# Cross-engine ordering of the shared transpose and projection PSUM bank in the memory stage

A Trainium2 kernel in raw Bass, reviewed for correctness before it was run.

## The reference

~~~python
import numpy as np
import jax
import jax.numpy as jnp
def _softmax(x, axis=-1):
    return jax.nn.softmax(x, axis=axis)
def _gelu(x):
    return jax.nn.gelu(x, approximate=True)
def _silu(x):
    return jax.nn.silu(x)
def _sigmoid(x):
    return jax.nn.sigmoid(x)
def _layernorm(x, axis=-1, eps=1e-05):
    m = jnp.mean(x, axis=axis, keepdims=True)
    v = jnp.var(x, axis=axis, keepdims=True)
    return (x - m) / jnp.sqrt(v + eps)
def _scatter_add(tgt, idx, src, axis=0):
    return tgt.at[idx].add(src)
def _segment_sum(src, seg, n):
    return jax.ops.segment_sum(src, seg, n)
kernel_name = 'mk_hybrid_d1_jaxref_r8_6f90a3'
def setup_inputs(seed: int=0):
    np.random.seed(seed)
    _w = jnp.asarray
    def _L0_attn_a_setup():
        import math
        import jax, jax.numpy as jnp
        import numpy as np
        N_EMBD = 128
        N_HEAD = 16
        B, T = (2, 256)
        def _heads(t):
            b, s, d = t.shape
            return t.reshape(b, s, N_HEAD, d // N_HEAD).transpose(0, 2, 1, 3)
        key = jax.random.key(seed)
        ks = jax.random.split(key, 7)
        D = N_EMBD
        s = 0.02
        return {'x': jax.random.normal(ks[0], (B, T, D), dtype=jnp.float32), 'w_attn': jax.random.normal(ks[1], (2 * D, D), dtype=jnp.float32) * s, 'b_attn': jnp.zeros((2 * D,), dtype=jnp.float32), 'w_k2': jax.random.normal(ks[2], (D, D), dtype=jnp.float32) * s, 'b_k2': jnp.zeros((D,), dtype=jnp.float32), 'w_proj': jax.random.normal(ks[3], (D, D), dtype=jnp.float32) * s, 'b_proj': jnp.zeros((D,), dtype=jnp.float32)}
    _L0_attn_a_in = _L0_attn_a_setup()
    def _L0_attn_b_setup():
        import jax, jax.numpy as jnp
        import numpy as np
        from jax import lax
        D_MODEL, D_STATE, D_CONV, D_INNER, DT_RANK = (128, 16, 4, 256, 64)
        B_SZ, SEQ = (2, 128)
        def silu(v):
            return v * jax.nn.sigmoid(v)
        def _mamba_fwd(x, W_in, conv_w, conv_b, W_x, W_dt, b_dt, A_log, D, W_out):
            b, l, _ = x.shape
            xz = x @ W_in
            x_e, z = jnp.split(xz, 2, axis=-1)
            xc = lax.conv_general_dilated(x_e.transpose(0, 2, 1), conv_w, window_strides=(1,), padding=[(D_CONV - 1, 0)], dimension_numbers=('NCH', 'OIH', 'NCH'), feature_group_count=D_INNER)
            xc = (xc + conv_b[None, :, None]).transpose(0, 2, 1)
            xc = silu(xc)
            x_dbl = xc @ W_x
            delta_r = x_dbl[..., :DT_RANK]
            Bmat = x_dbl[..., DT_RANK:DT_RANK + D_STATE]
            Cmat = x_dbl[..., DT_RANK + D_STATE:]
            delta = jax.nn.softplus(delta_r @ W_dt + b_dt)
            A = -jnp.exp(A_log)
            deltaA = jnp.exp(delta[..., None] * A[None, None])
            deltaB_x = delta[..., None] * Bmat[:, :, None, :] * xc[..., None]
            def combine(left, right):
                a_l, b_l = left
                a_r, b_r = right
                return (a_r * a_l, a_r * b_l + b_r)
            _, H = lax.associative_scan(combine, (deltaA, deltaB_x), axis=1)
            y = jnp.einsum('bldn,bln->bld', H, Cmat) + xc * D[None, None, :]
            y = y * silu(z)
            return y @ W_out
        key = jax.random.key(seed)
        ks = jax.random.split(key, 10)
        s = lambda fan: 1.0 / np.sqrt(fan)
        x = jax.random.normal(ks[0], (B_SZ, SEQ, D_MODEL), jnp.float32)
        W_in = jax.random.normal(ks[1], (D_MODEL, 2 * D_INNER), jnp.float32) * s(D_MODEL)
        conv_w = jax.random.normal(ks[2], (D_INNER, 1, D_CONV), jnp.float32) * s(D_CONV)
        conv_b = jax.random.normal(ks[3], (D_INNER,), jnp.float32) * 0.01
        W_x = jax.random.normal(ks[4], (D_INNER, DT_RANK + 2 * D_STATE), jnp.float32) * s(D_INNER)
        W_dt = jax.random.normal(ks[5], (DT_RANK, D_INNER), jnp.float32) * s(DT_RANK)
        b_dt = jax.random.normal(ks[6], (D_INNER,), jnp.float32) * 0.01
        A_log = jnp.log(jnp.tile(jnp.arange(1, D_STATE + 1, dtype=jnp.float32), (D_INNER, 1)))
        Dparam = jnp.ones((D_INNER,), jnp.float32)
        W_out = jax.random.normal(ks[7], (D_INNER, D_MODEL), jnp.float32) * s(D_INNER)
        return {'x': x, 'W_in': W_in, 'conv_w': conv_w, 'conv_b': conv_b, 'W_x': W_x, 'W_dt': W_dt, 'b_dt': b_dt, 'A_log': A_log, 'D': Dparam, 'W_out': W_out}
    _L0_attn_b_in = _L0_attn_b_setup()
    def _L0_ffn_setup():
        import jax, jax.numpy as jnp
        import numpy as np
        D_MODEL = 128
        HIDDEN = 256
        N_EXPERTS = 8
        TOP_K = 2
        key = jax.random.key(seed)
        ks = jax.random.split(key, 9)
        s = 0.02
        x = jax.random.normal(ks[0], (4, 256, D_MODEL), dtype=jnp.float32)
        sw1 = jax.random.normal(ks[1], (D_MODEL, HIDDEN), dtype=jnp.float32) * s
        sw2 = jax.random.normal(ks[2], (D_MODEL, HIDDEN), dtype=jnp.float32) * s
        sw3 = jax.random.normal(ks[3], (HIDDEN, D_MODEL), dtype=jnp.float32) * s
        ew1 = jax.random.normal(ks[4], (N_EXPERTS, D_MODEL, HIDDEN), dtype=jnp.float32) * s
        ew2 = jax.random.normal(ks[5], (N_EXPERTS, D_MODEL, HIDDEN), dtype=jnp.float32) * s
        ew3 = jax.random.normal(ks[6], (N_EXPERTS, HIDDEN, D_MODEL), dtype=jnp.float32) * s
        rw = jax.random.normal(ks[7], (D_MODEL, N_EXPERTS), dtype=jnp.float32) * s
        rb = jax.random.normal(ks[8], (N_EXPERTS,), dtype=jnp.float32) * s
        return {'x': x, 'sw1': sw1, 'sw2': sw2, 'sw3': sw3, 'ew1': ew1, 'ew2': ew2, 'ew3': ew3, 'rw': rw, 'rb': rb}
    _L0_ffn_in = _L0_ffn_setup()
    _d = {'L0_attn_a_x': _L0_attn_a_in['x'], 'L0_attn_a_w_attn': _L0_attn_a_in['w_attn'], 'L0_attn_a_b_attn': _L0_attn_a_in['b_attn'], 'L0_attn_a_w_k2': _L0_attn_a_in['w_k2'], 'L0_attn_a_b_k2': _L0_attn_a_in['b_k2'], 'L0_attn_a_w_proj': _L0_attn_a_in['w_proj'], 'L0_attn_a_b_proj': _L0_attn_a_in['b_proj'], 'L0_attn_b_W_in': _L0_attn_b_in['W_in'], 'L0_attn_b_conv_w': _L0_attn_b_in['conv_w'], 'L0_attn_b_conv_b': _L0_attn_b_in['conv_b'], 'L0_attn_b_W_x': _L0_attn_b_in['W_x'], 'L0_attn_b_W_dt': _L0_attn_b_in['W_dt'], 'L0_attn_b_b_dt': _L0_attn_b_in['b_dt'], 'L0_attn_b_A_log': _L0_attn_b_in['A_log'], 'L0_attn_b_D': _L0_attn_b_in['D'], 'L0_attn_b_W_out': _L0_attn_b_in['W_out'], 'L0_ffn_sw1': _L0_ffn_in['sw1'], 'L0_ffn_sw2': _L0_ffn_in['sw2'], 'L0_ffn_sw3': _L0_ffn_in['sw3'], 'L0_ffn_ew1': _L0_ffn_in['ew1'], 'L0_ffn_ew2': _L0_ffn_in['ew2'], 'L0_ffn_ew3': _L0_ffn_in['ew3'], 'L0_ffn_rw': _L0_ffn_in['rw'], 'L0_ffn_rb': _L0_ffn_in['rb']}
    _x0 = _d['L0_attn_a_x']
    _d['L0_attn_a_x'] = jax.random.normal(jax.random.fold_in(jax.random.key(seed), 1), (4, 1024, 128), dtype=_x0.dtype)
    del _x0
    return _d
def reference(L0_attn_a_x, L0_attn_a_w_attn, L0_attn_a_b_attn, L0_attn_a_w_k2, L0_attn_a_b_k2, L0_attn_a_w_proj, L0_attn_a_b_proj, L0_attn_b_W_in, L0_attn_b_conv_w, L0_attn_b_conv_b, L0_attn_b_W_x, L0_attn_b_W_dt, L0_attn_b_b_dt, L0_attn_b_A_log, L0_attn_b_D, L0_attn_b_W_out, L0_ffn_sw1, L0_ffn_sw2, L0_ffn_sw3, L0_ffn_ew1, L0_ffn_ew2, L0_ffn_ew3, L0_ffn_rw, L0_ffn_rb):
    def _L0_attn_a_ref(x, w_attn, b_attn, w_k2, b_k2, w_proj, b_proj):
        import math
        import jax, jax.numpy as jnp
        import numpy as np
        N_EMBD = 128
        N_HEAD = 16
        B, T = (2, 256)
        def _heads(t):
            b, s, d = t.shape
            return t.reshape(b, s, N_HEAD, d // N_HEAD).transpose(0, 2, 1, 3)
        b, t, d = x.shape
        hd = d // N_HEAD
        scale = 1.0 / math.sqrt(hd)
        qk = x @ w_attn.T + b_attn
        q, k = jnp.split(qk, 2, axis=-1)
        q, k, v = (_heads(q), _heads(k), _heads(x))
        scores = jnp.einsum('bhqd,bhkd->bhqk', q, k) * scale
        causal = jnp.tril(jnp.ones((t, t), dtype=bool))
        scores = jnp.where(causal, scores, -jnp.inf)
        y_ar = jnp.einsum('bhqk,bhkd->bhqd', jax.nn.softmax(scores, axis=-1), v)
        e = v[:, :, 1:, :] - y_ar[:, :, :-1, :]
        q2 = q[:, :, 1:, :]
        k2 = _heads(x[:, :-1] @ w_k2.T + b_k2)
        qa = -jax.nn.leaky_relu(-q2 * scale, negative_slope=0.02)
        ka = jax.nn.sigmoid(k2 * scale * 0.02)
        ma = jnp.einsum('bhqd,bhkd->bhqk', qa, ka)
        ma = jnp.where(jnp.tril(jnp.ones((t - 1, t - 1), dtype=bool)), ma, 0.0)
        y_ma = jnp.einsum('bhqk,bhkd->bhqd', ma, e)
        y_ma = jnp.concatenate([jnp.zeros_like(y_ma[:, :, :1, :]), y_ma], axis=2)
        def merge(z):
            return z.transpose(0, 2, 1, 3).reshape(b, t, d)
        out = merge(y_ar) @ w_proj.T + b_proj + (merge(y_ma) @ w_proj.T + b_proj)
        return out
    def _L0_attn_b_ref(x, W_in, conv_w, conv_b, W_x, W_dt, b_dt, A_log, D, W_out):
        import jax, jax.numpy as jnp
        import numpy as np
        from jax import lax
        D_MODEL, D_STATE, D_CONV, D_INNER, DT_RANK = (128, 16, 4, 256, 64)
        B_SZ, SEQ = (2, 128)
        def silu(v):
            return v * jax.nn.sigmoid(v)
        def _mamba_fwd(x, W_in, conv_w, conv_b, W_x, W_dt, b_dt, A_log, D, W_out):
            b, l, _ = x.shape
            xz = x @ W_in
            x_e, z = jnp.split(xz, 2, axis=-1)
            xc = lax.conv_general_dilated(x_e.transpose(0, 2, 1), conv_w, window_strides=(1,), padding=[(D_CONV - 1, 0)], dimension_numbers=('NCH', 'OIH', 'NCH'), feature_group_count=D_INNER)
            xc = (xc + conv_b[None, :, None]).transpose(0, 2, 1)
            xc = silu(xc)
            x_dbl = xc @ W_x
            delta_r = x_dbl[..., :DT_RANK]
            Bmat = x_dbl[..., DT_RANK:DT_RANK + D_STATE]
            Cmat = x_dbl[..., DT_RANK + D_STATE:]
            delta = jax.nn.softplus(delta_r @ W_dt + b_dt)
            A = -jnp.exp(A_log)
            deltaA = jnp.exp(delta[..., None] * A[None, None])
            deltaB_x = delta[..., None] * Bmat[:, :, None, :] * xc[..., None]
            def combine(left, right):
                a_l, b_l = left
                a_r, b_r = right
                return (a_r * a_l, a_r * b_l + b_r)
            _, H = lax.associative_scan(combine, (deltaA, deltaB_x), axis=1)
            y = jnp.einsum('bldn,bln->bld', H, Cmat) + xc * D[None, None, :]
            y = y * silu(z)
            return y @ W_out
        return _mamba_fwd(x, W_in, conv_w, conv_b, W_x, W_dt, b_dt, A_log, D, W_out)
    def _L0_ffn_ref(x, sw1, sw2, sw3, ew1, ew2, ew3, rw, rb):
        import jax, jax.numpy as jnp
        import numpy as np
        D_MODEL = 128
        HIDDEN = 256
        N_EXPERTS = 8
        TOP_K = 2
        shared = jnp.einsum('bth,hd->btd', jax.nn.silu(jnp.einsum('btd,dh->bth', x, sw1)) * jnp.einsum('btd,dh->bth', x, sw2), sw3)
        probs = jax.nn.softmax(jnp.einsum('btd,de->bte', x, rw) + rb, axis=-1)
        w, idx = jax.lax.top_k(probs, TOP_K)
        w = w / jnp.sum(w, axis=-1, keepdims=True)
        gates = jnp.sum(w[..., None] * jax.nn.one_hot(idx, N_EXPERTS, dtype=x.dtype), axis=-2)
        h = jax.nn.silu(jnp.einsum('btd,edh->beth', x, ew1)) * jnp.einsum('btd,edh->beth', x, ew2)
        eout = jnp.einsum('beth,ehd->betd', h, ew3)
        routed = jnp.einsum('betd,bte->btd', eout, gates)
        return shared + routed
    x = L0_attn_a_x
    x = x + _L0_attn_a_ref(_layernorm(x, axis=-1), L0_attn_a_w_attn, L0_attn_a_b_attn, L0_attn_a_w_k2, L0_attn_a_b_k2, L0_attn_a_w_proj, L0_attn_a_b_proj)
    x = x + _L0_ffn_ref(_layernorm(x, axis=-1), L0_ffn_sw1, L0_ffn_sw2, L0_ffn_sw3, L0_ffn_ew1, L0_ffn_ew2, L0_ffn_ew3, L0_ffn_rw, L0_ffn_rb)
    x = x + _L0_attn_b_ref(_layernorm(x, axis=-1), L0_attn_b_W_in, L0_attn_b_conv_w, L0_attn_b_conv_b, L0_attn_b_W_x, L0_attn_b_W_dt, L0_attn_b_b_dt, L0_attn_b_A_log, L0_attn_b_D, L0_attn_b_W_out)
    x = x + _L0_ffn_ref(_layernorm(x, axis=-1), L0_ffn_sw1, L0_ffn_sw2, L0_ffn_sw3, L0_ffn_ew1, L0_ffn_ew2, L0_ffn_ew3, L0_ffn_rw, L0_ffn_rb)
    return x
_drawn_inputs = setup_inputs
def setup_inputs(seed=0):
    import zlib
    import numpy as np
    out = dict(_drawn_inputs(seed))
    spreads = {'L0_attn_a_b_attn': (0.0, 0.1),
     'L0_attn_a_b_k2': (0.0, 2.0),
     'L0_attn_a_b_proj': (0.0, 0.1),
     'L0_attn_b_D': (1.0, 0.2)}
    factors = {'L0_attn_a_w_k2': 8.0,
     'L0_attn_b_conv_b': 8.0,
     'L0_attn_b_b_dt': 8.0,
     'L0_ffn_sw1': 4.683,
     'L0_ffn_sw2': 4.617,
     'L0_ffn_sw3': 4.602,
     'L0_ffn_ew1': 6.695,
     'L0_ffn_ew2': 6.652,
     'L0_ffn_ew3': 6.667,
     'L0_ffn_rw': 7.877,
     'L0_ffn_rb': 8.0}
    for name, (base, spread) in spreads.items():
        noise = np.random.default_rng([zlib.crc32(name.encode()), seed]).standard_normal(out[name].shape)
        drawn = base * np.exp(spread * noise) if base else spread * noise
        out[name] = jnp.asarray(drawn.astype(out[name].dtype))
    for name, factor in factors.items():
        out[name] = (out[name] * factor).astype(out[name].dtype)
    return out
~~~

## The kernel before

This version failed with a data race:

~~~text
PsumBankConflict: PSUM bank conflict (core 0): PE WRITE(mem_ps_p) and the earlier Activation READ(mem_ps_p) both use PSUM bank 6, partitions 0-31, and nothing orders them: the earlier instruction is Activation instruction #413 and engine PE is only synchronized with Activation instructions through #412. Two engines may not access one 2048-byte PSUM bank within the same 32-partition quadrant at the same time, reads included and whether or not their bytes overlap (here partitions 0-127 on Activation and 0-127 on PE): the bank is one single-ported RAM per partition and the hardware does not arbitrate. On trn2 the NEFF runs to completion and NRT reports TRAINIUM_NC_ERROR_TYPE_PSUM_COLLISION (NRT_EXEC_COMPLETED_WITH_ERR, code 1004), a colliding read can return corrupted data and a colliding Activation or DVE write is mostly dropped; measured for every pairing of a PE write, an Activation read or write and a DVE read or write in one block, clean across quadrants and across banks. Order the two with a semaphore wait, or put them on different banks. (neuron-cc's scheduler fences such pairs, in a pass concourse does not run; Tile serializes the accesses to each PSUM bank.)
Prior Instruction I-7389 : ACT Activation wait:S[mem_ka_turned]>=3 out=[dt.float32@mem_ka2_set:[[512, 128], [1, 512]]] in=[dt.float32@mem_ps_p_set:[[512, 128], [1, 512]], 0, 1, 0] func=ActivationFunctionType.Copy  update:S[mem_ka_ready]++1
[cut]
~~~

Parts that the change does not touch are left out, as marked.

~~~python
from contextlib import ExitStack
import concourse.bass as bass
from concourse import mybir
ALU = mybir.AluOpType
ACT = mybir.ActivationFunctionType
AX = mybir.AxisListType
F32 = mybir.dt.float32
BF16 = mybir.dt.bfloat16
I32 = mybir.dt.int32
P = 128
B, T, D = 4, 1024, 128
N = B * T
HEADS, HD = 16, 8
GH = 4
GPB = HEADS // GH
GROUPS = B * GPB
BLK = T // P
PARTS = 3
COMBOS = PARTS * PARTS
KROWS = COMBOS * HD
MROW = 96
SCALE = HD ** -0.5
EPS = 1e-5
MINUS = -1e30
UNIT = 512
UPT = UNIT // P
ds = bass.ds
class Mem:
    def __init__(self, nc, ctx, stage):
        self.nc, self.ctx, self.stage, self.sems = nc, ctx, stage, []
    def sb(self, name, shape, dt=F32):
        return self.ctx.enter_context(self.nc.sbuf_tensor(f"{self.stage}_{name}", shape, dt))
    def ps(self, name, shape, dt=F32):
        return self.ctx.enter_context(self.nc.psum_tensor(f"{self.stage}_{name}", shape, dt))
    def sem(self, name):
        self.sems.append(self.ctx.enter_context(self.nc.semaphore(f"{self.stage}_{name}")))
# ... lines 37 to 118 left out
def project(nc, dram, c, a):
    with ExitStack() as ctx:
# ... lines 121 to 146 left out
        vp_ready, xT_made, xT_ready, mm_done = (m.pair(n) for n in ("vp_ready", "xT_made", "xT_ready", "mm_done"))
        q_ready, k_ready, ka_ready, qa_ready = (m.pair(n) for n in ("q_ready", "k_ready", "ka_ready", "qa_ready"))
        part1, rest1, part2, part3 = (m.pair(n) for n in ("part1", "rest1", "part2", "part3"))
        xn_stored, vp_stored, f_stored, parts_stored = (m.pair(n) for n in ("xn_st", "vp_st", "f_st", "parts_st"))
# ... lines 151 to 155 left out
        with nc.Block() as block:
# ... lines 157 to 190 left out
            def _(dve):
# ... lines 192 to 224 left out
                def split_first(i, k):
                    dve.wait_ge(q_ready[k], i + 1)
                    nc.vector.scalar_tensor_tensor(f[k][:, 2, :], f[k][:, 0, :], 0.02, f[k][:, 0, :],
                                                   ALU.mult, ALU.min).then_inc(qa_ready[k], 1)
                    dve.wait_ge(k_ready[k], i + 1)
                    dve.wait_ge(parts_stored[k], i * 16)
# ... lines 231 to 246 left out
            def _(pe):
# ... lines 248 to 257 left out
                with pe.Fori(0, B) as i:
                    for k in range(2):
# ... lines 260 to 266 left out
                        pe.wait_ge(k_ready[1 - k], i + k)
                        pe.wait_ge(ka_ready[1 - k], i + k)
                        for j in range(3):
                            nc.tensor.matmul(psq[j][:], wT[:, j, :], xnT[k][:], start=True, stop=True).then_inc(mm_done[k], 1)
            @block.scalar
            def _(act):
# ... lines 273 to 281 left out
                def features(i, k):
# ... lines 283 to 288 left out
                    act.wait_ge(mm_done[k], i * 3 + 3)
                    nc.scalar.activation(f[k][:, 3, :], psq[2][:], ACT.Sigmoid, bias=sbias[:, 2:3], scale=SCALE * 0.02).then_inc(ka_ready[k], 1)
                def second_part(i, k):
                    act.wait_ge(rest1[k], i + 1)
                    nc.scalar.activation(parts[k][:, :, 1, :], r[k][:], ACT.Copy).then_inc(part2[k], 1)
                    act.wait_ge(qa_ready[k], i + 1)
                    act.wait_ge(ka_ready[k], i + 1)
                    act.dma_start(dram["fT"][:, :, (ds(i * T + k * UNIT, UNIT) if not isinstance(i, int) else slice(i * T + k * UNIT, i * T + (k + 1) * UNIT))].rearrange("q p t -> p q t"),
                                  f[k][:, 2:4, :]).then_inc(f_stored[k], 16)
# ... lines 298 to 337 left out
QW = 512
UNITS = [(0, j) for j in range(4)] + [(1, j) for j in range(8)]
UPG = len(UNITS)
STACKS = 4
RING = 4
SROWS = KROWS + PARTS
# ... lines 344 to 351 left out
STEPS = [s for u in range(UPG) for s in steps_of(u)]
SPG = len(STEPS)
ENDS = [max(n for n, s in enumerate(STEPS) if s[0] == u) for u in range(UPG)]
DIAGONALS = [u for u in range(UPG) if on_diagonal(u)]
DPG = len(DIAGONALS)
def row_tiles():
    out = []
    for half in range(2):
        for blk in range(BLK):
            w = min((blk + 1) * P - half * QW, QW)
            if w <= 0:
                continue
# ... lines 364 to 366 left out
ROWT = row_tiles()
NROW = len(ROWT)
TPG = NROW + 1
PV_LAG = 3
EARLY = 10
ROW_STEPS = 12
TURN_STEP = 13
# ... lines 374 to 391 left out
ROWS_HERE = spread(list(range(EARLY, NROW)), range(ROW_STEPS))
ROWS_THERE = spread(list(range(EARLY)), range(TURN_STEP, SPG))
BANKS = 3
KEEP_AT = (ENDS[UPG - 1] + PV_LAG - SPG, ENDS[3] + PV_LAG)
TURN_AT = (KEEP_AT[0] + 2, KEEP_AT[1] + 2)
# ... lines 397 to 409 left out
ORDER = ring_order()
RPP = len(ORDER)
FIRST = NROW + 1 + EARLY
LAST_HERE = max(x for x, q in enumerate(ORDER) if q[2] == "here")
MAX_AT = [x for x, q in enumerate(ORDER) if q[2] == "max"][0]
ATTN_STRIDES = sorted({4, 8, 16, 4 * RPP, 4 * SPG, 4 * UPG, 4 * DPG, 64})
O_AT = [[x for x, q in enumerate(ORDER) if q[2:] == ("o", ch)][0] for ch in range(2)]
# ... lines 417 to 433 left out
def attention(nc, dram, c):
    with ExitStack() as ctx:
# ... lines 436 to 546 left out
        def split_max(dve, g, nth_last):
            flat = nm[:].rearrange("p h j -> p (h j)")
            dve.wait_ge(rows_free, now(nth_last))
            nc.vector.tensor_tensor(nm[:, :, BLK // 2:], nm[:, :, BLK // 2:], nm1[:], ALU.min).then_inc(joined, 1)
            dve.wait_ge(joined, now(g + 1))
            nc.vector.tensor_copy(nparts[:, 0, :], flat).then_inc(split_a, 1)
# ... lines 553 to 665 left out
                load_stack(sp, 0, 0)
                for k in range(2):
                    sp.dma_start(vc[k][:], vp[0, k]).then_inc(v_loaded[k], 16)
                load_stack(sp, 1, 1)
                sp.wait_ge(ones_ready, 1)
                for k in range(STACKS):
                    sp.dma_start(ks[k][KROWS:SROWS].rearrange("s h t -> s (h t)"), ones[:]).then_inc(ones_stored, 16)
                load_stack(sp, 2, 2)
                store_max(sp, 0, NROW + 1)
                sp_group(sp, 0, 0, 0, False, True, True, vp[0, 2])
                turns = Turns(sp, "attn_sp", ATTN_STRIDES)
                with sp.Fori(0, rounds) as turn:
                    for k in range(4):
                        g = Linear(turns, turn) * 4 + (k + 1)
                        sp_group(sp, g, turn * 4 + (k + 1), (k + 1) % 4, True, True, True,
                                 vp[turn + (k + 3) // 4, (k + 3) % 4])
                    turns.step()
                for g in range(GROUPS - 3, GROUPS):
                    last = g + 1 == GROUPS
                    sp_group(sp, g, g, g % 4, True, not last, False,
                             vp[(g + 2) // 4, (g + 2) % 4] if g + 2 < GROUPS else None)
                store_y(sp, GROUPS - 1, 1, nth(GROUPS - 1, RPP - 1) + 1)
                for ch in range(2):
                    sp.wait_ge(y_stored[ch], GROUPS * 16)
            @block.tensor
            def _(pe):
                for n in range(NROW):
                    row_tile(0, n, 1, n % BANKS, max(n + 1 - BANKS, 0))
                turn_max(0, NROW % BANKS, NROW + 1 - BANKS)
                for n in range(EARLY):
                    row_tile(1, n, 1, (NROW + 1 + n) % BANKS, NROW + 2 + n - BANKS)
                pe.wait_ge(ones_stored, STACKS * 16)
                pe_group(0, 0, lambda by: 1)
                turns = Turns(pe, "attn_pe", ATTN_STRIDES)
                with pe.Fori(0, rounds) as turn:
                    i = Linear(turns, turn)
                    for k in range(4):
                        pe_group(i * 4 + (k + 1), (k + 1) % 4, lambda by: i + ((k + 1 + by) // 4 + 1))
                    turns.step()
                for g in range(GROUPS - 3, GROUPS):
                    pe_group(g, g % 4, lambda by: (g + by) // 4 + 1)
                for u in late:
                    weighted(GROUPS - 1, (GROUPS - 1) % 4, u)
                turn_o(GROUPS - 1, 1, 0, nth(GROUPS - 1, RPP - 1))
            @block.vector
            def _(dve):
                nc.vector.memset(ones[:], 1.0).then_inc(ones_ready, 1)
                for n in range(NROW):
                    max_tile(0, n, n % BANKS, n + 1)
                split_max(dve, 0, NROW)
                keep_max(dve, 0, NROW % BANKS, NROW + 1)
                for n in range(EARLY):
                    max_tile(1, n, (NROW + 1 + n) % BANKS, NROW + 2 + n)
                dve_group(dve, 0)
                turns = Turns(dve, "attn_dve", ATTN_STRIDES)
                with dve.Fori(0, rounds) as turn:
                    i = Linear(turns, turn)
                    for k in range(4):
                        dve_group(dve, i * 4 + (k + 1))
                    turns.step()
                for g in range(GROUPS - 3, GROUPS):
                    dve_group(dve, g)
                divide(dve, GROUPS - 1, 1, 0, nth(GROUPS - 1, RPP - 1) + 1)
            @block.scalar
            def _(act):
                act_group(act, 0, 0, False)
                turns = Turns(act, "attn_act", ATTN_STRIDES)
                with act.Fori(0, rounds) as turn:
                    i = Linear(turns, turn)
                    for k in range(4):
                        act_group(act, i * 4 + (k + 1), (k + 1) % 4, True)
                    turns.step()
                for g in range(GROUPS - 3, GROUPS):
                    act_group(act, g, g % 4, True)
                keep_o(act, GROUPS - 1, 1)
            @block.gpsimd
            def _(pool):
                for k in range(2):
                    nc.gpsimd.memset(vw[k][:], 0.0).then_inc(filled, 1)
                pool.wait_ge(filled, 2)
                widen(pool, 0, 0, 1)
                pool_group(pool, 0, 0, True, 1)
                turns = Turns(pool, "attn_pool", ATTN_STRIDES)
                with pool.Fori(0, rounds) as turn:
                    i = Linear(turns, turn)
                    for k in range(4):
                        pool_group(pool, i * 4 + (k + 1), (k + 1) % 4, True, i * 2 + ((k + 2) // 2 + 1))
                    turns.step()
                for g in range(GROUPS - 3, GROUPS):
                    pool_group(pool, g, g % 4, g + 1 < GROUPS, (g + 1) // 2 + 1)
        m.clear()
HALF = BLK // 2
RTILES = 4
AM_RING = 2
BLOCKS = B * BLK
HALVES = B * 2
def memory(nc, dram, c, a):
    with ExitStack() as ctx:
        m = Mem(nc, ctx, "mem")
        wrow, wT = m.sb("wrow", [P, P]), m.sb("wT", [P, P])
        brow, bias2 = m.sb("brow", [P, P]), m.sb("bias2", [P, P])
        qr = [m.sb(f"qr{k}", [P, GH, T]) for k in range(2)]
        kr = [m.sb(f"kr{k}", [P, GH, T]) for k in range(2)]
        kaT, qaT = ([m.sb(f"{n}{k}", [P, T]) for k in range(2)] for n in ("kaT", "qaT"))
        yt, vs, e = ([m.sb(f"{n}{k}", [P, BLK, D]) for k in range(2)] for n in ("yt", "vs", "e"))
        ew = [m.sb(f"ew{k}", [P, BLK, HEADS, 32]) for k in range(2)]
        ka = [m.sb(f"ka{k}", [P, HALF, P]) for k in range(3)]
        x, xb = ([m.sb(f"{n}{k}", [P, BLK, D]) for k in range(2)] for n in ("x", "xb"))
        x1 = [m.sb(f"x1{k}", [P, HALF, D]) for k in range(2)]
        state = [m.sb(f"state{k}", [P, P]) for k in range(2)]
        am = [m.sb(f"am{s}", [P, RTILES, GPB, P]) for s in range(AM_RING)]
        ysT = [m.sb(f"ysT{k}", [P, HALF, P]) for k in range(2)]
        ps_a = [m.ps(f"ps_a{r}", [P, GPB, P]) for r in range(RTILES)]
        ps_y = [m.ps(f"ps_y{k}", [P, HALF, P]) for k in range(2)]
        ps_p = m.ps("ps_p", [P, HALF, P])
        ps_s = m.ps("ps_s", [P, UNIT])
        w_loaded, w_turned, w_ready, bias_ready = (m.sem(n) for n in ("w_ld", "w_turned", "w_ready", "bias_ready"))
        r_loaded, y_loaded, v_loaded, ka_loaded, qa_loaded, x_loaded = (m.pair(n) for n in ("r_ld", "y_ld", "v_ld", "ka_ld", "qa_ld", "x_ld"))
        blank, e_ready, ew_ready, ka_turned, ka_ready = (m.sem(n) for n in ("blank", "e_ready", "ew_ready", "ka_turned", "ka_ready"))
        state_done, state_ready, a_done, a_ready, y_done = (m.sem(n) for n in ("state_done", "state_ready", "a_done", "a_ready", "y_done"))
        ys_ready, p_done, xb_ready, x1_ready, x1_stored, passed, passed_sp = (m.sem(n) for n in ("ys_ready", "p_done", "xb_ready", "x1_ready", "x1_st", "passed", "passed_sp"))
        feature = [dram["fT"][q].rearrange("(g d r) (b t) -> b r d g t", g=GPB, d=HD, b=B) for q in range(2)]
        yar = dram["yar"].rearrange("(b g) (j p) n -> b g p j n", b=B, p=P)
        def load_batch(sp, i):
            k = i % 2
            if i >= 2:
                sp.wait_ge(a_done, (i - 1) * BLK)
            for r in range(RTILES):
                sp.dma_start(kr[k][32 * r:32 * r + HD], feature[1][i, r]).then_inc(r_loaded[k], 16)
                sp.dma_start(qr[k][32 * r:32 * r + HD], feature[0][i, r]).then_inc(r_loaded[k], 16)
            if i >= 2:
                sp.wait_ge(ka_turned, (i - 1) * 2)
            sp.dma_start(kaT[k][:], dram["fT"][1, :, i * T:(i + 1) * T]).then_inc(ka_loaded[k], 16)
            if i >= 2:
                sp.wait_ge(y_done, (i - 1) * BLK)
                sp.wait_ge(e_ready, i - 1)
                sp.sem_inc(passed_sp, 1)
            for g in range(GPB):
                sp.dma_start(yt[k][:, :, g * GH * HD:(g + 1) * GH * HD], yar[i, g]).then_inc(y_loaded[k], 16)
            sp.dma_start(vs[k][:], dram["xn"][i * T + 1:(i + 1) * T + 1, :].rearrange("(j p) d -> p j d", p=P)).then_inc(v_loaded[k], 16)
            sp.dma_start(qaT[k][:], dram["fT"][0, :, i * T:(i + 1) * T]).then_inc(qa_loaded[k], 16)
            if i >= 2:
                sp.wait_ge(xb_ready, i - 1)
            sp.dma_start(x[k][:], a["x"][i * T:(i + 1) * T, :].rearrange("(j p) d -> p j d", p=P)).then_inc(x_loaded[k], 16)
        def products(t):
            i, b = t // BLK, t % BLK
            k = i % 2
            if b == 0:
                nc.tensor.wait_ge(r_loaded[k], (i // 2 + 1) * 2 * RTILES * 16)
            nc.tensor.wait_ge(a_ready, t * RTILES)
            for g in range(GPB):
                for r in range(RTILES):
                    at = slice(32 * r, 32 * r + HD)
                    done = nc.tensor.matmul(ps_a[r][:, g, :], kr[k][at, g, b * P:(b + 1) * P], qr[k][at, g, b * P:(b + 1) * P],
                                            start=True, stop=True)
            done.then_inc(a_done, 1)
        def outputs(t):
            i, b, half = t // BLK, t % BLK, t // HALF
            k = i % 2
            out = ps_y[half % 2][:, b % HALF, :]
            if b == 0:
                nc.tensor.wait_ge(y_loaded[k], (i // 2 + 1) * GPB * 16)
                nc.tensor.wait_ge(qa_loaded[k], (i // 2 + 1) * 16)
            if b % HALF == 0 and half >= 2:
                nc.tensor.wait_ge(ys_ready, half - 1)
            nc.tensor.matmul(out, yt[k][:, b, :], c["ident"][:], start=True, stop=False, skip_group_check=True)
            if b:
                nc.tensor.wait_ge(state_ready, i * (BLK - 1) + b)
                nc.tensor.matmul(out, state[b % 2][:], qaT[k][:, b * P:(b + 1) * P], start=False, stop=False, skip_group_check=True)
            else:
                nc.tensor.wait_ge(ew_ready, (i + 1) * GH)
            for r in range(RTILES):
                nc.tensor.wait_ge(a_ready, t * RTILES + r + 1)
                for g in range(GPB):
                    done = nc.tensor.matmul(out[32 * g:32 * g + 32], ew[k][:, b, g * GH + r, :], am[t % AM_RING][:, r, g, :],
                                            start=False, stop=r == RTILES - 1, skip_group_check=True)
            done.then_inc(y_done, 1)
        def turn_ka(half):
            if half % 2 == 0:
                nc.tensor.wait_ge(ka_loaded[half // 2 % 2], (half // 4 + 1) * 16)
            if half:
                nc.tensor.wait_ge(ka_ready, half)
            else:
                nc.tensor.wait_ge(w_ready, 1)
            if half >= 3:
                nc.tensor.wait_ge(x1_ready, half - 2)
            for b in range(HALF):
                at = (half % 2 * HALF + b) * P
                done = nc.tensor.transpose(ps_p[:, b, :], kaT[half // 2 % 2][:, at:at + P], c["ident"][:])
            done.then_inc(ka_turned, 1)
        def add_state(t):
            i, b = t // BLK, t % BLK
            nc.tensor.wait_ge(ka_ready, t // HALF + 1)
            if b == 0:
                nc.tensor.wait_ge(e_ready, i + 1)
            nc.tensor.wait_ge(state_ready, i * (BLK - 1) + b)
            nc.tensor.matmul(ps_s[:, 0:P], ka[t // HALF % 3][:, b % HALF, :], e[i % 2][:, b, :], start=b == 0, stop=True,
                             skip_group_check=True).then_inc(state_done, 1)
        def project_half(half):
            nc.tensor.wait_ge(ys_ready, half + 1)
            nc.tensor.wait_ge(ka_ready, min(half + 2, HALVES))
            nc.tensor.wait_ge(x1_ready, half)
            for b in range(HALF):
                done = nc.tensor.matmul(ps_p[:, b, :], ysT[half % 2][:, b, :], wT[:], start=True, stop=True)
            done.then_inc(p_done, 1)
        def make_e(dve, i):
            k, n = i % 2, i // 2
            dve.wait_ge(v_loaded[k], n * 16 + 16)
            dve.wait_ge(y_loaded[k], (n + 1) * GPB * 16)
            if i >= 2:
                dve.wait_ge(state_done, (i - 1) * (BLK - 1))
                dve.wait_ge(ew_ready, (i - 1) * GH)
            nc.vector.tensor_tensor(e[k][:], vs[k][:], yt[k][:], ALU.subtract).then_inc(e_ready, 1)
        def mask_products(dve, t):
            dve.wait_ge(a_done, t + 1)
            if t >= AM_RING:
                dve.wait_ge(y_done, t - AM_RING + 1)
            for r in range(RTILES):
                nc.vector.tensor_tensor(am[t % AM_RING][:, r], ps_a[r][:], c["strict"][:], ALU.mult).then_inc(a_ready, 1)
        def mask_state(dve, t):
            i, b = t // BLK, t % BLK
            dve.wait_ge(state_done, i * (BLK - 1) + b + 1)
            if t:
                dve.wait_ge(y_done, t)
            nc.vector.tensor_tensor(state[(b + 1) % 2][:], ps_s[:, 0:P], c["same_head"][:], ALU.mult).then_inc(state_ready, 1)
        def add_x(dve, half):
            i = half // 2
            dve.wait_ge(p_done, half + 1)
            dve.wait_ge(xb_ready, i + 1)
            if half >= 2:
                dve.wait_ge(x1_stored, (half - 1) * 16)
            at = half % 2 * HALF
            nc.vector.tensor_tensor(x1[half % 2][:], ps_p[:], xb[i % 2][:, at:at + HALF, :], ALU.add).then_inc(x1_ready, 1)
        with nc.Block() as block:
            @block.sync
            def _(sp):
                sp.dma_start(wrow[:], a["w_proj"]).then_inc(w_loaded, 16)
                sp.dma_start(brow[:], a["b_proj"].rearrange("(o n) -> o n", o=1).broadcast_to([P, P])).then_inc(w_loaded, 16)
                for i in range(B):
                    load_batch(sp, i)
            @block.tensor
            def _(pe):
                pe.wait_ge(w_loaded, 32)
                nc.tensor.transpose(ps_p[:, 0, :], wrow[:], c["ident"][:]).then_inc(w_turned, 1)
                products(0)
                turn_ka(0)
                for t in range(BLOCKS):
                    if t + 1 < BLOCKS:
                        products(t + 1)
                    outputs(t)
                    if t % BLK < BLK - 1:
                        add_state(t)
                    if t % HALF == 1 and t // HALF + 1 < HALVES:
                        turn_ka(t // HALF + 1)
                    if t % HALF == 2 and t >= HALF:
                        project_half(t // HALF - 1)
                project_half(HALVES - 1)
            @block.vector
            def _(dve):
                mask_products(dve, 0)
                make_e(dve, 0)
                for t in range(BLOCKS):
                    if t + 1 < BLOCKS:
                        mask_products(dve, t + 1)
                    if t % BLK < BLK - 1:
                        mask_state(dve, t)
                    if t % HALF == 2 and t >= HALF:
                        add_x(dve, t // HALF - 1)
                    if t % BLK == 3 and t // BLK + 1 < B:
                        make_e(dve, t // BLK + 1)
                add_x(dve, HALVES - 1)
            @block.scalar
            def _(act):
                def keep_ka(half):
                    act.wait_ge(ka_turned, half + 1)
                    if half >= 3:
                        before = half - 2
                        act.wait_ge(state_done, before // 2 * (BLK - 1) + (HALF if before % 2 else 0))
                    nc.scalar.activation(ka[half % 3][:], ps_p[:], ACT.Copy).then_inc(ka_ready, 1)
                def keep_y(half):
                    act.wait_ge(y_done, (half + 1) * HALF)
                    if half >= 2:
                        act.wait_ge(p_done, half - 1)
                    nc.scalar.activation(ysT[half % 2][:], ps_y[half % 2][:], ACT.Copy).then_inc(ys_ready, 1)
                def store_x1(half):
                    act.wait_ge(x1_ready, half + 1)
                    act.dma_start(dram["x1"][half * HALF * P:(half + 1) * HALF * P, :].rearrange("(j p) d -> p j d", p=P),
                                  x1[half % 2][:]).then_inc(x1_stored, 16)
                act.wait_ge(w_turned, 1)
                nc.scalar.activation(wT[:], ps_p[:, 0, :], ACT.Copy).then_inc(w_ready, 1)
                keep_ka(0)
                for half in range(HALVES):
                    if half + 1 < HALVES:
                        keep_ka(half + 1)
                    if half >= 1:
                        store_x1(half - 1)
                    keep_y(half)
                store_x1(HALVES - 1)
                act.wait_ge(x1_stored, HALVES * 16)
            @block.gpsimd
            def _(pool):
                def widen(i):
                    k = i % 2
                    pool.wait_ge(e_ready, i + 1)
                    if i >= 2:
                        pool.wait_ge(y_done, (i - 1) * BLK)
                    pool.sem_inc(passed, 1)
                    for r in range(GH):
                        nc.gpsimd.tensor_copy(ew[k][:].rearrange("p j (g h) n -> p j g h n", h=GH)[:, :, :, r, r * HD:(r + 1) * HD],
                                              e[k][:].rearrange("p j (g h d) -> p j g h d", g=GPB, h=GH)[:, :, :, r, :]).then_inc(ew_ready, 1)
                def add_bias(i):
                    pool.wait_ge(x_loaded[i % 2], i // 2 * 16 + 16)
                    if i >= 2:
                        pool.wait_ge(x1_ready, (i - 1) * 2)
                    pool.sem_inc(passed, 1)
                    nc.gpsimd.tensor_tensor(xb[i % 2][:], x[i % 2][:], bias2[:].unsqueeze(1).broadcast_to([P, BLK, P]), ALU.add).then_inc(xb_ready, 1)
                for k in range(2):
                    nc.gpsimd.memset(ew[k][:], 0.0).then_inc(blank, 1)
                pool.wait_ge(blank, 2)
                widen(0)
                pool.wait_ge(w_loaded, 32)
                nc.gpsimd.tensor_scalar(bias2[:], brow[:], 2.0, 1.0, ALU.mult, ALU.mult).then_inc(bias_ready, 1)
                pool.wait_ge(bias_ready, 1)
                add_bias(0)
                for i in range(1, B):
                    widen(i)
                    add_bias(i)
        m.clear()
EXPERTS, HIDDEN, TOP = 8, 256, 2
HC = HIDDEN // P
TILES_IN = N // P
SUB = 2
ROWS = SUB * P
TILES_EX = TOP * N // ROWS + EXPERTS
REGION = N + ROWS
EW = 2 * HIDDEN + HC * D
IDLE = EXPERTS * REGION
FULL = TOP * N // ROWS
ROWS_EX = IDLE + (TILES_EX - FULL) * ROWS
PADS = EXPERTS + TILES_EX - FULL
XROW = D + 2
TOKEN, GATE = D, D + 1
PADROW = TOP * N
AHEAD = 8
OUTS = 4
ROUTE_STRIDES = [2, 4, 8, 16, 32, 128]
EXPERT_STRIDES = [AHEAD, 16, SUB * 16]
def unit_no(i, k):
    return slice(i * 2 + k, i * 2 + k + 1) if isinstance(i, int) else ds(i * 2 + k, 1)
def past(s, n):
    return not isinstance(s, int) or s >= n
def ffn(nc, dram, c, a, stage, src, dst):
    with ExitStack() as ctx:
        m = Mem(nc, ctx, stage)
        w = m.sb("w", [P, EXPERTS, EW])
        count = m.sb("count", [P, EXPERTS])
        base = m.sb("base", [P, N // P, D]) if dst is not None else None
        base_loaded = m.sem("base_ld")
        t = table_memory(m)
        w_loaded = m.sem("w_ld")
        route(nc, dram, c, a, stage + "r", src, w, w_loaded, count, t)
        run_experts(nc, dram, c, stage + "e", w, w_loaded, t, base, base_loaded)
        if dst is not None:
            join(nc, dram, stage + "j", dst, base, base_loaded)
        m.clear()
def route(nc, dram, c, a, stage, src, w, w_loaded, count, t):
    with ExitStack() as ctx:
        m = Mem(nc, ctx, stage)
        sw1, sw3 = m.sb("sw1", [P, 2, HIDDEN]), m.sb("sw3", [P, HC, D])
        rw, rb = m.sb("rw", [P, EXPERTS]), m.sb("rb", [P, EXPERTS])
        ones, before = m.sb("ones", [P, P], BF16), m.sb("before", [P, P], BF16)
        x = [m.sb(f"x{k}", [P, UPT, D]) for k in range(2)]
        xr = [m.sb(f"xr{k}", [P, UPT, D]) for k in range(2)]
        stats, mv = m.sb("stats", [P, UPT, 6]), [m.sb(f"mv{k}", [P, UPT, 2]) for k in range(2)]
        veps, power, rstd = m.sb("veps", [P, UPT]), m.sb("power", [P, UPT]), [m.sb(f"rstd{k}", [P, UPT]) for k in range(2)]
        xn = [m.sb(f"xn{k}", [P, TOP, UPT, XROW]) for k in range(2)]
        ids = m.sb("ids", [P, TOP, 2 * B * UPT], I32)
        xnT = [m.sb(f"xnT{k}", [P, UNIT]) for k in range(2)]
        logits, top = m.sb("logits", [P, UPT, EXPERTS]), m.sb("top", [P, UPT, EXPERTS])
        index, order = m.sb("index", [P, UPT, EXPERTS], mybir.dt.uint32), m.sb("order", [P, UPT, EXPERTS])
        number = m.sb("number", [P, UPT, EXPERTS])
        region = m.sb("region", [P, EXPERTS])
        gap = m.sb("gap", [P, TOP, UPT])
        tanh = m.sb("tanh", [P, TOP, UPT])
        pick = m.sb("pick", [P, TOP, UPT, EXPERTS])
        chosen = m.sb("chosen", [P, UPT + 1, EXPERTS], BF16)
        row, rows = m.sb("row", [P, UPT, EXPERTS]), m.sb("rows", [P, TOP, UPT, EXPERTS])
        rowf, pos = m.sb("rowf", [P, TOP, UPT]), [m.sb(f"pos{k}", [P, TOP, UPT], I32) for k in range(2)]
        act1 = [m.sb(f"act{h}", [P, UNIT]) for h in range(HC)]
        hid = [m.sb(f"hid{h}", [P, UNIT]) for h in range(HC)]
        base = [m.sb(f"base{k}", [P, UPT, D]) for k in range(2)]
        zeros = m.sb("zeros", [P, PADS * SUB, XROW])
        counti = m.sb("counti", [1, EXPERTS], I32)
        ps_x, ps_r = m.ps("ps_x", [P, UNIT]), m.ps("ps_r", [P, UPT, EXPERTS])
        ps_k = m.ps("ps_k", [P, UPT + 1, EXPERTS])
        ps_h = [[m.ps(f"ps_h{w}{h}", [P, UNIT]) for h in range(HC)] for w in range(2)]
        ps_o = m.ps("ps_o", [P, UPT, D])
        s_loaded, ready, passed, counted = m.sem("s_ld"), m.sem("ready"), m.sem("passed"), m.sem("counted")
        x_loaded, xr_loaded, xT_made, stored = m.pair("x_ld"), m.pair("xr_ld"), m.sem("xT_made"), m.pair("stored")
        stat, mean, veps_ready, rstd_ready, xn_ready = (m.sem(n) for n in ("stat", "mean", "veps", "rstd", "xn"))
        xT_ready, r_done, logits_ready, top_ready, index_ready, order_ready = (m.sem(n) for n in ("xT", "r_done", "logits", "top", "index", "order"))
# ... lines 1067 to 1575 left out
def routing_scratch(nc, m, dram, stages):
    for name, shape, dt in (("ex", (ROWS_EX, XROW), F32), ("ey", (PADROW + PADS * ROWS, D), F32), ("base", (N, D), F32)):
        dram[name] = nc.dram_tensor(f"{name}_dram", shape, dt).ap()
# ... lines 1579 to 1581 left out
INNER, STATES, TAPS, DT_RANK = 256, 16, 4, 64
CH = INNER // P
BC = 2 * STATES
NS = STATES * CH
ITEMS = 9
AT = {2: [0], 3: [1], 4: [2], 5: [3], 6: [4], 7: [5, 6], 8: [7], 9: [8, 9], 10: [10, 11], 11: [12], 12: [13], 13: [14], 14: [15]}
FINISH_AT, OUT_AT = 2, 3
LAG = 2
SCAN_STRIDES = sorted({1, 2, 4, 16, 48, STATES, NS, ITEMS, UPT})
# ... lines 1591 to 2029 left out
def build(nc, x, w_attn, b_attn, w_k2, b_k2, w_proj, b_proj, W_in, conv_w, conv_b, W_x, W_dt, b_dt, A_log, D_skip, W_out,
          sw1, sw2, sw3, ew1, ew2, ew3, rw, rb, y):
    rows = x.rearrange("b t d -> (b t) d")
    def scratch(name, shape, dt=F32):
        return nc.dram_tensor(name, shape, dt).ap()
# ... lines 2035 to 2050 left out
_INS = ["L0_attn_a_x", "L0_attn_a_w_attn", "L0_attn_a_b_attn", "L0_attn_a_w_k2", "L0_attn_a_b_k2", "L0_attn_a_w_proj",
# ... lines 2052 to 2054 left out
_OUTS = [((4, 1024, 128), "float32")]
def kernel(**inputs):
# ... lines 2057 to 2062 left out
    for name in _INS:
        a = _np.ascontiguousarray(inputs[name])
        arrays[f"in_{name}_dram"] = a
        args.append(nc.dram_tensor(f"in_{name}_dram", a.shape, _mybir.dt.from_np(a.dtype), kind="ExternalInput").ap())
    for i, (shape, dtype) in enumerate(_OUTS):
        dt = _mybir.dt.from_np(_np.dtype(dtype))
        args.append(nc.dram_tensor(f"out_{i}_dram", shape, dt, kind="ExternalOutput").ap())
# ... lines 2070 to 2073 left out
~~~

## The change

The memory stage uses the single bank `ps_p` both for turning `kaT` blocks, which ScalarE copies into the `ka` ring, and for the output projection, which VectorE adds to `xb`. The change adjusts the `ka_ready` count that `project_half` waits for. TensorE should then write the projection only after ScalarE has copied out every turned half issued so far. The turn stays ahead of the projection, so the state updates do not stall.

~~~diff
--- before.py
+++ after.py
@@ -862,9 +862,9 @@
             nc.tensor.matmul(ps_s[:, 0:P], ka[t // HALF % 3][:, b % HALF, :], e[i % 2][:, b, :], start=b == 0, stop=True,
                              skip_group_check=True).then_inc(state_done, 1)
         def project_half(half):
             nc.tensor.wait_ge(ys_ready, half + 1)
-            nc.tensor.wait_ge(ka_ready, min(half + 2, HALVES))
+            nc.tensor.wait_ge(ka_ready, min(half + 3, HALVES))
             nc.tensor.wait_ge(x1_ready, half)
             for b in range(HALF):
                 done = nc.tensor.matmul(ps_p[:, b, :], ysT[half % 2][:, b, :], wT[:], start=True, stop=True)
             done.then_inc(p_done, 1)
~~~

## The check

The check is the build for the chip, then a run in the instruction-level simulator with its race detector on. The run must end, and the outputs must be finite and agree with the reference within bounds. The ways it can end:

A. it passes
B. a data race: two accesses to the same memory (SBUF, PSUM or DRAM) that nothing orders, a PSUM bank conflict among them
C. a semaphore race: a wait that different increments can meet, or an increment or clear that is not ordered with a wait and can change what the wait sees
D. deadlock or hang: instructions wait on each other for ever, whether the build finds the cycle, the simulator stops, or the run times out
E. NaN or inf turns up in an output or on the way
F. wrong values: finite, but they differ from the reference by more than the check allows
G. a read of memory that was never written or still holds another tile's data, or an access out of bounds
H. the build refuses the kernel: no space, an operand or instruction that the hardware rules do not allow, or a check of the builder such as low-precision accumulation
I. the chip stops the program with an error

## The review, before the run

The riskiest object is bank 6, `ps_p`. It has one writer, TensorE (`turn_ka`, `project_half`, the first weight transpose), and two readers, ScalarE (`keep_ka`, the `wT` copy) and VectorE (`add_x`). The Trainium skill's PSUM page says any two engines on one bank and quadrant must be ordered, two reads included.

**Order on TensorE.** `turn_ka(h)` for h >= 1 runs at t = 4(h-1)+1, and `project_half(h)` runs at t = 4h+6. The sequence is turn 0 (before the loop), turn 1 (t=1), turn 2 (t=5), project 0 (t=6), turn 3 (t=9), project 1 (t=10), and so on to turn 7 (t=25), project 5 (t=26), project 6 (t=30), project 7. When `project_half(half)` starts, turns 0 to half+2 have been issued, capped at eight. The last ScalarE read is therefore `keep_ka(half + 2)`, which raises `ka_ready` to half+3. The new `min(half + 3, HALVES)` is that count for every half: 3, 4, 5, 6, 7, 8, 8, 8. The old half+2 left out the copy into `ka2` named in the error.

**Other edges on `ps_p`.**
- `turn_ka(h)` follows `project_half(h-3)` and waits `x1_ready` >= h-2, so `add_x(h-3)` has read the bank.
- Turns 1 and 2 follow turns only, and `wait_ge(ka_ready, half)` covers them. Turn 0 waits `w_ready`.
- Projects 6 and 7 have no turn before them, and `wait_ge(x1_ready, half)` covers them.
- ScalarE reads against VectorE reads are chained: `ka_ready`, project, `p_done`, `add_x`, `x1_ready`, next turn, `ka_turned`, `keep_ka`.

**Deadlock from the larger wait.** `project_half(half)` now needs `keep_ka(half+2)`, which ScalarE runs at the head of iteration half+1.
- That copy needs `ka_turned` >= half+3, given at t = 4half+5, one step earlier on TensorE. Its `state_done` count covers only blocks before 4half.
- Before it, ScalarE runs `store_x1(half-1)`, which needs project half-1, and `keep_y(half)`, which needs outputs through 4half+3 and `p_done` >= half-1. All of these precede t = 4half+6.
- At the end, project 6 needs `ka_ready` 8 and `ys_ready` 7, both from iteration 6. Project 7 needs `keep_y(7)`, and `store_x1(6)` before that needs only project 6. There is no cycle.

**The `ka` ring of three.** `keep_ka(3)` waits `state_done` >= 4, half 4 waits 7, half 5 waits 11, half 6 waits 14 and half 7 waits 18. Each equals the `add_state` count through the slot's previous user.

**Other banks.** Four `ps_a`, two `ps_y`, `ps_p` and `ps_s` make eight banks.
- `ps_a`: `products(t)` waits `a_ready` >= 4t.
- `ps_y`: reuse waits `ys_ready` >= half-1.
- `ps_s`: `add_state` waits `state_ready` >= 7i+b, so the previous masked read is over.
- Row tiles go to different banks. `start=True` in `ps_y` clears bits only over finished column groups.

**SBUF reuse.** `am` waits `y_done` >= t-1. `state` waits `y_done` >= t. `ysT` waits `p_done` >= half-1. `e`, `ew`, `kaT`, `yt`, `qaT`, `x` and `xb` each wait for their reader from two batches earlier. Load semaphores are pairs, and each is consumed before its slot is loaded again.

**Least trusted place.** `x1_stored` is a single semaphore for two `x1` buffers. `add_x(half)` waits (half-1)*16, while stores half-2 and half-1 may both be in flight, because nothing makes the second store wait for the first. The DMA page of the skill advises one semaphore per slot in flight. Both stores leave one queue about four blocks apart, so the data should be safe in the run. A strict semaphore check could object. The old half+2 matches a schedule with the turn after the projection, so the stage looks like a re-timed working version and this semaphore is probably older than the re-timing.

**Numerics and shapes.** Only a wait value changes, so operands, layouts and reads are as before. Later stages are not fully visible and are untouched.

A 0.81, B 0.06, C 0.06, D 0.02, E 0.01, F 0.02, G 0.01, H 0.005, I 0.005.

Forecast: A

## The result

The version failed with a semaphore race.

~~~text
SemaphoreRace: DVE (I-7214) waits for semaphore $235 mem_x1_st >= 16, which can be met by Activation (I-7391) (incremented it to 16) and also by Activation (I-7398) (incremented it to 32): on hardware the wait may pass after either.
~~~

## The repair

A later version passed the same check. Against the failing version:

~~~diff
--- before.py
+++ after.py
@@ -775,21 +775,22 @@
         state = [m.sb(f"state{k}", [P, P]) for k in range(2)]
         am = [m.sb(f"am{s}", [P, RTILES, GPB, P]) for s in range(AM_RING)]
         ysT = [m.sb(f"ysT{k}", [P, HALF, P]) for k in range(2)]
         ps_a = [m.ps(f"ps_a{r}", [P, GPB, P]) for r in range(RTILES)]
         ps_y = [m.ps(f"ps_y{k}", [P, HALF, P]) for k in range(2)]
         ps_p = m.ps("ps_p", [P, HALF, P])
         ps_s = m.ps("ps_s", [P, UNIT])
         w_loaded, w_turned, w_ready, bias_ready = (m.sem(n) for n in ("w_ld", "w_turned", "w_ready", "bias_ready"))
         r_loaded, y_loaded, v_loaded, ka_loaded, qa_loaded, x_loaded = (m.pair(n) for n in ("r_ld", "y_ld", "v_ld", "ka_ld", "qa_ld", "x_ld"))
+        x1_stored = m.pair("x1_st")
         blank, e_ready, ew_ready, ka_turned, ka_ready = (m.sem(n) for n in ("blank", "e_ready", "ew_ready", "ka_turned", "ka_ready"))
         state_done, state_ready, a_done, a_ready, y_done = (m.sem(n) for n in ("state_done", "state_ready", "a_done", "a_ready", "y_done"))
-        ys_ready, p_done, xb_ready, x1_ready, x1_stored, passed, passed_sp = (m.sem(n) for n in ("ys_ready", "p_done", "xb_ready", "x1_ready", "x1_st", "passed", "passed_sp"))
+        ys_ready, p_done, xb_ready, x1_ready, passed, passed_sp = (m.sem(n) for n in ("ys_ready", "p_done", "xb_ready", "x1_ready", "passed", "passed_sp"))
         feature = [dram["fT"][q].rearrange("(g d r) (b t) -> b r d g t", g=GPB, d=HD, b=B) for q in range(2)]
         yar = dram["yar"].rearrange("(b g) (j p) n -> b g p j n", b=B, p=P)
         def load_batch(sp, i):
             k = i % 2
             if i >= 2:
                 sp.wait_ge(a_done, (i - 1) * BLK)
             for r in range(RTILES):
                 sp.dma_start(kr[k][32 * r:32 * r + HD], feature[1][i, r]).then_inc(r_loaded[k], 16)
                 sp.dma_start(qr[k][32 * r:32 * r + HD], feature[0][i, r]).then_inc(r_loaded[k], 16)
@@ -887,19 +888,19 @@
             dve.wait_ge(state_done, i * (BLK - 1) + b + 1)
             if t:
                 dve.wait_ge(y_done, t)
             nc.vector.tensor_tensor(state[(b + 1) % 2][:], ps_s[:, 0:P], c["same_head"][:], ALU.mult).then_inc(state_ready, 1)
         def add_x(dve, half):
             i = half // 2
             dve.wait_ge(p_done, half + 1)
             dve.wait_ge(xb_ready, i + 1)
             if half >= 2:
-                dve.wait_ge(x1_stored, (half - 1) * 16)
+                dve.wait_ge(x1_stored[half % 2], half // 2 * 16)
             at = half % 2 * HALF
             nc.vector.tensor_tensor(x1[half % 2][:], ps_p[:], xb[i % 2][:, at:at + HALF, :], ALU.add).then_inc(x1_ready, 1)
         with nc.Block() as block:
             @block.sync
             def _(sp):
                 sp.dma_start(wrow[:], a["w_proj"]).then_inc(w_loaded, 16)
                 sp.dma_start(brow[:], a["b_proj"].rearrange("(o n) -> o n", o=1).broadcast_to([P, P])).then_inc(w_loaded, 16)
                 for i in range(B):
                     load_batch(sp, i)
@@ -944,30 +945,31 @@
                     nc.scalar.activation(ka[half % 3][:], ps_p[:], ACT.Copy).then_inc(ka_ready, 1)
                 def keep_y(half):
                     act.wait_ge(y_done, (half + 1) * HALF)
                     if half >= 2:
                         act.wait_ge(p_done, half - 1)
                     nc.scalar.activation(ysT[half % 2][:], ps_y[half % 2][:], ACT.Copy).then_inc(ys_ready, 1)
                 def store_x1(half):
                     act.wait_ge(x1_ready, half + 1)
                     act.dma_start(dram["x1"][half * HALF * P:(half + 1) * HALF * P, :].rearrange("(j p) d -> p j d", p=P),
-                                  x1[half % 2][:]).then_inc(x1_stored, 16)
+                                  x1[half % 2][:]).then_inc(x1_stored[half % 2], 16)
                 act.wait_ge(w_turned, 1)
                 nc.scalar.activation(wT[:], ps_p[:, 0, :], ACT.Copy).then_inc(w_ready, 1)
                 keep_ka(0)
                 for half in range(HALVES):
                     if half + 1 < HALVES:
                         keep_ka(half + 1)
                     if half >= 1:
                         store_x1(half - 1)
                     keep_y(half)
                 store_x1(HALVES - 1)
-                act.wait_ge(x1_stored, HALVES * 16)
+                for k in range(2):
+                    act.wait_ge(x1_stored[k], HALVES // 2 * 16)
             @block.gpsimd
             def _(pool):
                 def widen(i):
                     k = i % 2
                     pool.wait_ge(e_ready, i + 1)
                     if i >= 2:
                         pool.wait_ge(y_done, (i - 1) * BLK)
                     pool.sem_inc(passed, 1)
                     for r in range(GH):
~~~

## Why

**The fault.** All eight stores of `x1` raise one semaphore. The store is issued by `act.dma_start(dram["x1"]...)` with `.then_inc(x1_stored, 16)`, and it reads `x1[half % 2]`, so two buffers share the count. VectorE reuses a buffer after `dve.wait_ge(x1_stored, (half - 1) * 16)`.

The message names a wait for >= 16. `(half - 1) * 16` is 16 only for half = 2, so the wait is the one in `add_x(2)`, which overwrites `x1[0]`. The wait is meant for the store of half 0. The other increment named, to 32, is the second on this semaphore, which is the store of half 1.

**Why both can be in flight.** `store_x1(1)` waits only for `x1_ready` >= 2. `add_x(0)` and `add_x(1)` raise that, and neither waits on `x1_stored`, because of `if half >= 2`. Nothing on ScalarE waits for store 0 before store 1 is issued; the only wait on `x1_stored` there comes after the loop.

Store 1 is also always issued before the wait in `add_x(2)`.
- `add_x(2)` first waits `p_done` >= 3, so it follows `project_half(2)`.
- `project_half(2)` waits `ys_ready` >= 3, which is `keep_y(2)`.
- ScalarE runs `keep_ka(3)`, `store_x1(1)`, `keep_y(2)` in that order.

So two transfers, with no order between their completions, can each supply the 16. The same holds for later halves: `add_x(3)` waits for 32 while the store of half 2 may be in flight.

**Relation to the change.** The edited line is not the cause. The `x1_stored` lines are the same in the version before. That version stopped at the bank conflict on `ps_p`, where the ScalarE read waits `ka_turned` >= 3 and writes `ka2`, which is `keep_ka(2)`. The conflicting TensorE write is `project_half(0)`, which then waited only for two copies. That point comes before `add_x(2)`, so the run had not reached the semaphore race.

The new `min(half + 3, HALVES)` gives 3 for half 0, which covers `keep_ka(2)`. The run then went past the old stop, and the later passing version leaves the line alone.

**The repair.** Three edits form the cure:
- `x1_stored = m.pair("x1_st")`, with the old single semaphore taken out of the `m.sem` list, gives each buffer its own count.
- `.then_inc(x1_stored[half % 2], 16)` makes each store raise its own buffer's count.
- `dve.wait_ge(x1_stored[half % 2], half // 2 * 16)` waits for every earlier store of that buffer.

For half 2 the wait is `x1_stored[0]` >= 16. Only store 0 can have raised it. Store 2 is next on that semaphore, but it waits `x1_ready` >= 3, which `add_x(2)` raises after its own wait. For half 4 the wait is 32, from stores 0 and 2, and store 2 was issued after store 0 had been seen complete. There is never more than one store in flight per semaphore at a wait, so this is a real cure and not a silenced check.

The final loop, `act.wait_ge(x1_stored[k], HALVES // 2 * 16)`, only follows the split: four stores per buffer give 64 each. The old total of 128 was unambiguous, since it needed all eight stores.

**Not settled.** The run does not show whether store 0 was actually late, or whether any byte of `x1` was wrong. The checker reports what the order permits.

## On a chip

Harm is possible: by the Trainium skill's page "DMA: Bandwidth & Descriptors", each SDMA engine posts its own +1, so early engines of store 1 can complete the count of 16 while another engine of store 0 is still reading `x1[0]`, and `add_x(2)` would then overwrite rows not yet stored. The result would be wrong rows in `dram["x1"]`. The schedule puts the two stores several blocks apart, so how often it would happen is not shown.

## The review in hindsight

The review named the cause and chose another letter. Under "Least trusted place" it said that both stores may be in flight "because nothing makes the second store wait for the first" and that the page advises one semaphore per slot in flight, then gave C 0.06.

The step that went wrong is to let "so the data should be safe in the run" outweigh the next sentence, "A strict semaphore check could object", which was right. Distance in the schedule is not an order, and a wait that different increments can meet is itself the failure listed under C. The review then discounted it with "the stage looks like a re-timed working version", a guess from the old count that no run shown supported: the one run shown of the earlier version had stopped at `project_half(0)`, before any `add_x` waits on `x1_stored`.

One more step would have settled it. `project_half(2)` waits `ys_ready` >= 3, and ScalarE issues `store_x1(1)` before `keep_y(2)`, so store 1 is always issued when `add_x(2)` waits for 16.

Its analysis of `ps_p` was right: the new wait counts every turned half issued so far.

## What to carry to other kernels

When a fix removes the first reported fault, code that the failed run never reached has not been checked, so look at every wait after the old stopping point. For each DMA semaphore, ask whether a second transfer can be issued on it before the wait for the first has passed, with nothing that makes the second wait for the first; if so, a count below the total of the two does not say which one landed. Give each buffer slot its own semaphore, and let the next store on it depend on the reuse that waited for the last one. A long gap in the schedule does not replace that order.
